# A change to a kernel

A Trainium2 kernel in Tile for eight cores. Each change is traced through the code before it is run; then its result is given, and at the end why.

## The inputs

From the reference program:

~~~python
kernel_name = 'mk_prb_d1_jaxref_r8_114a4e'
~~~

The reference program's inputs, by name, type and shape, before any split over the cores:

~~~text
L0_attn_x: bfloat16 [4, 512, 256]
L0_attn_wq: bfloat16 [256, 2048]
L0_attn_w_down: bfloat16 [256, 128]
L0_attn_w_up: bfloat16 [128, 4096]
L0_attn_wo: bfloat16 [2048, 256]
L0_ffn_gate_w: bfloat16 [8, 256]
L0_ffn_w1: bfloat16 [8, 256, 176]
L0_ffn_w2: bfloat16 [8, 176, 256]
L0_ffn_w3: bfloat16 [8, 256, 176]
L0_ffn_sw1: bfloat16 [256, 176]
L0_ffn_sw2: bfloat16 [176, 256]
L0_ffn_sw3: bfloat16 [256, 176]
~~~

## The kernel

This version passes the check below.

~~~python
import numpy as np
import ml_dtypes
import concourse.bass as bass
import concourse.tile as tile
from concourse import mybir
from concourse.masks import make_identity
from concourse.kernels.custom_comms.operand import get_peer_info
from concourse.libnrt import ArmIdentity
BF = mybir.dt.bfloat16
F32 = mybir.dt.float32
U32 = mybir.dt.uint32
ACTF = mybir.ActivationFunctionType
ALU = mybir.AluOpType
ET = mybir.EngineType
def input_shard_spec():
    return {
        "L0_attn_x": (("core_a", "core_b"), None, None),
        "L0_attn_wq": (None, "hbm"),
        "L0_attn_w_up": (None, "hbm"),
        "L0_attn_wo": ("hbm", None),
        "L0_ffn_w1": ("hbm", None, None),
        "L0_ffn_w3": ("hbm", None, None),
        "L0_ffn_w2": ("hbm", None, None),
        "L0_ffn_sw1": (None, "hbm"),
        "L0_ffn_sw3": (None, "hbm"),
        "L0_ffn_sw2": ("hbm", None),
    }
def rope_tables():
    inv = 1.0 / 10000.0 ** (np.arange(0, 128, 2, dtype=np.float32) / np.float32(128))
    ang = np.arange(512, dtype=np.float32)[:, None] * inv[None, :].astype(np.float32)
    cos = np.cos(ang).T
    sin = np.sin(ang).T
    cos = np.concatenate([cos, cos], 0).astype(ml_dtypes.bfloat16)
    sin = np.concatenate([sin, sin], 0).astype(ml_dtypes.bfloat16)
    return np.ascontiguousarray(np.stack([cos, sin, -sin], 1))
def kernel(tc, ins, outs):
    nc = tc.nc
    x = ins["L0_attn_x"]
    out = outs[0]
    pid = nc.vector.partition_id()
    cs_dram = nc.inline_tensor(rope_tables(), name="rope_cs")
    from contextlib import ExitStack
    with ExitStack() as st:
        cpool = st.enter_context(tc.sbuf_pool(name="const", bufs=1))
        wpool = st.enter_context(tc.sbuf_pool(name="weights", bufs=1))
        apool = st.enter_context(tc.sbuf_pool(name="acts", bufs=1))
        rpool = st.enter_context(tc.sbuf_pool(name="rope", bufs=2))
        ppool = st.enter_context(tc.sbuf_pool(name="probs", bufs=2))
        opool = st.enter_context(tc.sbuf_pool(name="onorm", bufs=3))
        psp = st.enter_context(tc.psum_pool(name="ps", bufs=8))
        def smt():
            return psp.tile([128, 512], F32, name="bank")
        x_sb = apool.tile([128, 4, 256], BF, name="x_sb")
        xv = x.rearrange("b (i p) d -> p (b i) d", p=128)
        nc.sync.dma_start(x_sb[:, 0:2, :], xv[:, 0:2, :])
        nc.scalar.dma_start(x_sb[:, 2:4, :], xv[:, 2:4, :])
        wd = wpool.tile([128, 2, 128], BF, name="wd")
        nc.sync.dma_start(wd[:], ins["L0_attn_w_down"].rearrange("(p k) c -> p k c", k=2))
        gw_sb = wpool.tile([8, 256], BF, name="gw_sb")
        nc.sync.dma_start(gw_sb[:], ins["L0_ffn_gate_w"][:, :])
        wup = wpool.tile([128, 8, 2, 128], BF, name="wup")
        nc.sync.dma_start(wup[:].rearrange("p h s c -> p (h s c)"), ins["L0_attn_w_up"][:, :])
        wq = wpool.tile([128, 2, 1024], BF, name="wq")
        nc.sync.dma_start(wq[:], ins["L0_attn_wq"].rearrange("(p k) c -> p k c", k=2))
        cs = wpool.tile([128, 3, 512], BF, name="cs")
        nc.sync.dma_start(cs[:], cs_dram[:, :, :])
        w1 = wpool.tile([128, 4, 2, 176], BF, name="w1")
        w3 = wpool.tile([128, 4, 2, 176], BF, name="w3")
        sw1 = wpool.tile([128, 2, 88], BF, name="sw1")
        sw3 = wpool.tile([128, 2, 88], BF, name="sw3")
        nc.sync.dma_start(w1[:], ins["L0_ffn_w1"].rearrange("e (p k) h -> p e k h", k=2))
        nc.sync.dma_start(w3[:], ins["L0_ffn_w3"].rearrange("e (p k) h -> p e k h", k=2))
        nc.sync.dma_start(sw1[:], ins["L0_ffn_sw1"].rearrange("(p k) h -> p k h", k=2))
        nc.sync.dma_start(sw3[:], ins["L0_ffn_sw3"].rearrange("(p k) h -> p k h", k=2))
        wo = wpool.tile([128, 8, 256], BF, name="wo")
        nc.sync.dma_start(wo[:], ins["L0_attn_wo"].rearrange("(h p) d -> p h d", p=128))
        w2 = wpool.tile([128, 7, 256], BF, name="w2")
        w2f = ins["L0_ffn_w2"].rearrange("e h d -> (e h) d")
        sw2 = ins["L0_ffn_sw2"]
        nc.gpsimd.memset(w2[:, 6, :], 0.0)
        nc.sync.dma_start(w2[:, 0:5, :], w2f[0:640, :].rearrange("(j p) d -> p j d", p=128))
        nc.sync.dma_start(w2[0:64, 5, :], w2f[640:704, :])
        nc.sync.dma_start(w2[64:128, 5, :], sw2[0:64, :])
        nc.sync.dma_start(w2[0:24, 6, :], sw2[64:88, :])
        scr = cpool.tile([128, 2], F32, name="scr")
        nc.vector.memset(scr[:], 1.0)
        nc.scalar.activation(scr[:, 0:1], scr[:, 1:2], ACTF.Sqrt)
        ident = cpool.tile([128, 128], BF, name="ident")
        make_identity(nc, ident[:])
        warm = cpool.tile([128, 512], BF, name="warm")
        nc.gpsimd.memset(warm[:], 0.0)
        wps = smt()
        def warmup(n):
            for _ in range(n):
                nc.tensor.matmul(wps[:], lhsT=warm[:, 0:128], rhs=warm[:], start=True, stop=True)
        warmup(3)
        ones = cpool.tile([128, 128], BF, name="ones")
        nc.vector.memset(ones[:], 1.0)
        iota8 = cpool.tile([128, 8], F32, name="iota8")
        nc.gpsimd.iota(iota8[:], pattern=[[1, 8]], base=0, channel_multiplier=0, allow_small_or_imprecise_dtypes=True)
        iown = cpool.tile([128, 4], F32, name="iown")
        nc.vector.tensor_copy(iown[:], iota8[:, bass.ds((pid % 2) * 4, 4)])
        ckv1 = apool.tile([128, 4, 129], BF, name="ckv1")
        nc.vector.memset(ckv1[:, :, 128:129], 1.0)
        def tr_x(src, dst, eng):
            v = src[:].rearrange("p i (d k) -> p i k d", k=2)
            for h in range(2):
                ps = smt()
                pb = ps[:].bitcast(BF)[:, 0:512].rearrange("p (k t) -> p k t", k=2)
                for i in range(2):
                    for k in range(2):
                        nc.tensor.transpose(pb[:, k, i * 128 : (i + 1) * 128], v[:, 2 * h + i, k, :], ident[:])
                eng[h](dst[:, :, h * 256 : h * 256 + 256], pb)
        xT = apool.tile([128, 2, 512], BF, name="xT")
        tr_x(x_sb, xT, [nc.scalar.copy, nc.scalar.copy])
        warmup(4)
        stats = apool.tile([128, 4, 6], F32, name="stats")
        mv = apool.tile([128, 4, 2], F32, name="mv")
        for i in range(4):
            nc.vector.bn_stats(stats[:, i, :], x_sb[:, i, :])
            nc.vector.bn_aggr(mv[:, i, :], stats[:, i, :])
        vare = apool.tile([128, 4], F32, name="vare")
        nc.vector.tensor_scalar(vare[:], mv[:, :, 1], 1e-5, None, ALU.add)
        sd = apool.tile([128, 4], F32, name="sd")
        nc.scalar.activation(sd[:], vare[:], ACTF.Sqrt)
        rstd = apool.tile([128, 4], F32, name="rstd")
        nc.vector.reciprocal(rstd[:], sd[:])
        xn = apool.tile([128, 4, 256], BF, name="xn")
        for i in range(4):
            nc.vector.tensor_scalar(xn[:, i, :], x_sb[:, i, :], mv[:, i, 0:1], rstd[:, i : i + 1], ALU.subtract, ALU.mult)
        scr2 = cpool.tile([128, 1], F32, name="scr2")
        nc.scalar.activation(scr2[:], sd[:, 0:1], ACTF.Exp, scale=-1.0)
        xnT = apool.tile([128, 2, 512], BF, name="xnT")
        tr_x(xn, xnT, [nc.vector.tensor_copy, nc.vector.tensor_copy])
        gwT = apool.tile([128, 2, 8], BF, name="gwT")
        gps = smt()
        gpb = gps[:].bitcast(BF)[:, 0:16].rearrange("p (k e) -> p k e", k=2)
        gv = gw_sb[:].rearrange("e (d k) -> e k d", k=2)
        for k in range(2):
            nc.tensor.transpose(gpb[:, k, :], gv[:, k, :], ident[0:8, 0:8])
        nc.vector.tensor_copy(gwT[:], gpb)
        lps = smt()
        for k in range(2):
            nc.tensor.matmul(lps[:, 32:40], lhsT=ones[:], rhs=gwT[:, k, :], start=(k == 0), stop=(k == 1))
        for i in range(4):
            for k in range(2):
                nc.tensor.matmul(
                    lps[:, i * 8 : i * 8 + 8], lhsT=xT[:, k, i * 128 : (i + 1) * 128], rhs=gwT[:, k, :], start=(k == 0), stop=(k == 1)
                )
        mG = apool.tile([128, 4, 8], F32, name="mG")
        nc.vector.tensor_tensor(
            mG[:], lps[:, 32:40].unsqueeze(1).to_broadcast([128, 4, 8]), mv[:, :, 0:1].to_broadcast([128, 4, 8]), ALU.mult
        )
        lg = apool.tile([128, 4, 8], F32, name="lg")
        nc.vector.tensor_tensor(lg[:], lps[:, 0:32].rearrange("p (i e) -> p i e", e=8), mG[:], ALU.subtract)
        lg2 = apool.tile([128, 4, 8], F32, name="lg2")
        nc.vector.tensor_tensor(lg2[:], lg[:], rstd[:].unsqueeze(2).to_broadcast([128, 4, 8]), ALU.mult)
        eg = apool.tile([128, 4, 8], F32, name="eg")
        nc.scalar.activation(eg[:], lg2[:], ACTF.Exp, scale=-1.0)
        nc.vector.tensor_scalar(eg[:], eg[:], 1.0, None, ALU.add)
        sg = apool.tile([128, 4, 8], F32, name="sg")
        nc.vector.reciprocal(sg[:], eg[:])
        mx = apool.tile([128, 4, 8], F32, name="mx")
        mi = apool.tile([128, 4, 8], U32, name="mi")
        for i in range(4):
            nc.vector.max(mx[:, i, :], sg[:, i, :])
            nc.vector.max_index(mi[:, i, :], mx[:, i, :], sg[:, i, :])
        mif = apool.tile([128, 4, 2], F32, name="mif")
        nc.vector.tensor_copy(mif[:], mi[:, :, 0:2])
        den = apool.tile([128, 4], F32, name="den")
        nc.vector.scalar_tensor_tensor(den[:], mx[:, :, 0], 1e-20, mx[:, :, 1], ALU.add, ALU.add)
        rden = apool.tile([128, 4], F32, name="rden")
        nc.vector.reciprocal(rden[:], den[:])
        wts = apool.tile([128, 4, 2], F32, name="wts")
        nc.vector.scalar_tensor_tensor(
            wts[:], mx[:, :, 0:2], 1.25, rden[:].unsqueeze(2).to_broadcast([128, 4, 2]), ALU.mult, ALU.mult
        )
        eq = apool.tile([128, 4, 2, 4], F32, name="eq")
        nc.vector.tensor_tensor(
            eq[:], iown[:].unsqueeze(1).unsqueeze(1).to_broadcast([128, 4, 2, 4]), mif[:].unsqueeze(3).to_broadcast([128, 4, 2, 4]), ALU.is_equal
        )
        nc.vector.tensor_tensor(eq[:], eq[:], wts[:].unsqueeze(3).to_broadcast([128, 4, 2, 4]), ALU.mult)
        cown = apool.tile([128, 4, 4], F32, name="cown")
        nc.vector.tensor_tensor(cown[:], eq[:, :, 0, :], eq[:, :, 1, :], ALU.add)
        ckvT = apool.tile([128, 512], BF, name="ckvT")
        ps = smt()
        for k in range(2):
            nc.tensor.matmul(ps[:], lhsT=wd[:, k, :], rhs=xnT[:, k, :], start=(k == 0), stop=(k == 1))
        nc.scalar.copy(ckvT[:], ps[:])
        wk = wpool.tile([128, 4, 2, 2, 64], BF, name="wk")
        for s in range(2):
            nc.gpsimd.tensor_copy(wk[:, :, s], wup[:, :, 0, :].rearrange("p (g a) (c s) -> p g s a c", g=4, s=2)[:, :, s])
        wqv = wq[:].rearrange("p k (g c s) -> p k g s c", g=4, s=2)
        cos_b = cs[:, 0:1, :].to_broadcast([128, 2, 512])
        sin_b = cs[:, 1:3, :]
        rot_all = apool.tile([128, 4, 2, 2, 512], BF, name="rot_all")
        kr_all = rot_all[:, :, 0]
        qr_all = rot_all[:, :, 1]
        def rope(g, w, mm):
            raw = rpool.tile([128, 2, 512], BF, name="raw", bufs=4)
            for h in range(2):
                ps = smt()
                mm(ps, h)
                nc.scalar.copy(raw[:, h, :], ps[:])
            A = rpool.tile([128, 2, 512], BF, name="A", bufs=3)
            B = rpool.tile([128, 2, 512], BF, name="B", bufs=3)
            nc.vector.tensor_tensor(A[:], raw[:], cos_b, ALU.mult)
            (nc.vector if g == 0 else nc.gpsimd).tensor_tensor(B[:], raw[:], sin_b, ALU.mult)
            nc.vector.tensor_tensor(rot_all[:, g, w], A[:], B[:, ::-1, :], ALU.add)
        def proj(g):
            def mmq(ps, h):
                for k in range(2):
                    nc.tensor.matmul(ps[:], lhsT=wqv[:, k, g, h, :], rhs=xnT[:, k, :], start=(k == 0), stop=(k == 1))
            def mmk(ps, h):
                nc.tensor.matmul(ps[:], lhsT=wk[:, g, h].rearrange("p a c -> p (a c)"), rhs=ckvT[:], start=True, stop=True)
            rope(g, 1, mmq)
            rope(g, 0, mmk)
        proj(0)
        ps = smt()
        cb = ps[:].bitcast(BF)[:, 0:512].rearrange("p (i c) -> p i c", c=128)
        for i in range(4):
            nc.tensor.transpose(cb[:, i, :], ckvT[:, i * 128 : (i + 1) * 128], ident[:])
        nc.scalar.copy(ckv1[:, :, 0:128], cb)
        gt = apool.tile([128, 4, 896], BF, name="gt")
        nc.gpsimd.memset(gt[:, :, 792:896], 0.0)
        def moe_up(i, c):
            segs = (0, 1) if c == 0 else (2, 3)
            ts = slice(i * 128, (i + 1) * 128)
            hu = []
            for wt, swt in ((w1, sw1), (w3, sw3)):
                ps = smt()
                hu.append(ps)
                for k in range(2):
                    nc.tensor.matmul(
                        ps[:, 0:352].rearrange("p (e h) -> p e h", e=2),
                        lhsT=xnT[:, k, ts],
                        rhs=wt[:, segs[0] : segs[0] + 2, k, :],
                        start=(k == 0),
                        stop=(k == 1),
                    )
                if c == 1:
                    for k in range(2):
                        nc.tensor.matmul(ps[:, 352:440], lhsT=xnT[:, k, ts], rhs=swt[:, k, :], start=(k == 0), stop=(k == 1))
            hps, ups = hu
            width = 352 if c == 0 else 440
            th = opool.tile([128, 440], F32, name="th", bufs=2)
            nc.scalar.activation(th[:, 0:width], hps[:, 0:width], ACTF.Tanh, scale=0.5)
            sl = opool.tile([128, 440], BF, name="sl")
            nc.vector.scalar_tensor_tensor(sl[:, 0:width], th[:, 0:width], 1.0, hps[:, 0:width], ALU.add, ALU.mult)
            for n, e in enumerate(segs):
                nc.vector.scalar_tensor_tensor(
                    gt[:, i, e * 176 : e * 176 + 176],
                    ups[:, n * 176 : n * 176 + 176],
                    cown[:, i, e : e + 1],
                    sl[:, n * 176 : n * 176 + 176],
                    ALU.mult,
                    ALU.mult,
                )
            if c == 1:
                nc.vector.scalar_tensor_tensor(gt[:, i, 704:792], ups[:, 352:440], 0.5, sl[:, 352:440], ALU.mult, ALU.mult)
        gT = apool.tile([128, 7, 512], BF, name="gT")
        def gtr(m):
            w = 128
            ps = smt()
            pb = ps[:].bitcast(BF)[:, 0:512]
            for i in range(4):
                nc.tensor.transpose(pb[0:w, i * 128 : (i + 1) * 128], gt[:, i, m * 128 : m * 128 + w], ident[:])
            (nc.scalar.copy if m % 2 or m > 3 else nc.vector.tensor_copy)(gT[0:w, m, :], pb[0:w, :])
        wvT = wpool.tile([128, 8, 128], BF, name="wvT")
        wvo = wpool.tile([128, 8, 256], BF, name="wvo")
        def wvo_tr():
            ps = smt()
            pb = ps[:].bitcast(BF).rearrange("p (h l) -> p h l", h=8)
            for h in range(8):
                nc.tensor.transpose(pb[:, h, :], wup[:, h, 1, :], ident[:])
            nc.vector.tensor_copy(wvT[:], pb)
        def wvo_mm(g):
            ps = smt()
            pv = ps[:].rearrange("p (b d) -> p b d", d=256)
            for h in range(2):
                nc.tensor.matmul(pv[:, h, :], lhsT=wvT[:, g * 2 + h, :], rhs=wo[:, g * 2 + h, :], start=True, stop=True)
            nc.scalar.copy(wvo[:, g * 2 : g * 2 + 2, :], pv)
        oT = apool.tile([128, 8, 512], BF, name="oT")
        ri_all = apool.tile([128, 4, 4, 2], F32, name="ri_all")
        SCALE = 128.0 ** -0.5
        pts = [None] * 4
        POFF = [0, 512, 1024, 896]
        def scores(g):
            pt = ppool.tile([128, 2, 1280], BF, name="pt")
            pts[g] = pt
            for js in ((0,), (1, 3), (2,)):
                scs = [smt(), smt()]
                o0 = POFF[js[0]]
                n = 0
                for j in js:
                    w = 512 - 128 * j
                    for s in range(2):
                        for a in range(2):
                            pr = slice(a * 64, a * 64 + 64)
                            nc.tensor.matmul(
                                scs[a][:, n : n + w],
                                lhsT=kr_all[pr, g, s, j * 128 : (j + 1) * 128],
                                rhs=qr_all[pr, g, s, j * 128 : 512],
                                start=(s == 0),
                                stop=(s == 1),
                            )
                    n += w
                for a in range(2):
                    nc.scalar.activation(pt[:, a, o0 : o0 + n], scs[a][:, 0:n], ACTF.Exp, scale=SCALE)
                for j in js:
                    dg = pt[:, :, POFF[j] : POFF[j] + 128]
                    nc.gpsimd.affine_select(dg, dg, pattern=[[0, 2], [1, 128]], compare_op=ALU.is_ge, fill=0.0, base=0, channel_multiplier=-1)
        def attv(g, i):
            pt = pts[g]
            av = smt()
            for a in range(2):
                for j in range(i + 1):
                    c0 = POFF[j] + (i - j) * 128
                    nc.tensor.matmul(
                        av[:, a * 129 : a * 129 + 129],
                        lhsT=pt[:, a, c0 : c0 + 128],
                        rhs=ckv1[:, j, :],
                        start=(j == 0),
                        stop=(j == i),
                    )
            avv = av[:, 0:258].rearrange("p (a c) -> p a c", c=129)
            ri = ri_all[:, g, i, :]
            nc.vector.reciprocal(ri, avv[:, :, 128])
            on = opool.tile([128, 2, 128], BF, name="on")
            nc.vector.tensor_tensor(on[:], avv[:, :, 0:128], ri.unsqueeze(2).to_broadcast([128, 2, 128]), ALU.mult)
            ab = av[:].bitcast(BF)[:, 768:1024].rearrange("p (a t) -> p a t", a=2)
            for a in range(2):
                nc.tensor.transpose(ab[:, a, :], on[:, a, :], ident[:])
            nc.scalar.copy(oT[:, 2 * g : 2 * g + 2, i * 128 : (i + 1) * 128], ab)
        base = apool.tile([128, 4, 256], F32, name="base")
        part = apool.tile([128, 4, 256], BF, name="part")
        pos = [None] * 4
        def out_a(i):
            po = smt()
            pos[i] = po
            ts = slice(i * 128, (i + 1) * 128)
            for m in range(7):
                w = 128
                nc.tensor.matmul(po[:, 0:256], lhsT=gT[0:w, m, ts], rhs=w2[0:w, m, :], start=(m == 0), stop=(m == 6))
        def out_base(i):
            nc.vector.scalar_tensor_tensor(base[:, i, :], x_sb[:, i, :], 0.5, pos[i][:, 0:256], ALU.mult, ALU.add)
        def out_b(i):
            po = smt()
            ts = slice(i * 128, (i + 1) * 128)
            for h in range(8):
                nc.tensor.matmul(po[:, 0:256], lhsT=oT[:, h, ts], rhs=wvo[:, h, :], start=(h == 0), stop=(h == 7))
            nc.vector.tensor_tensor(part[:, i, :], base[:, i, :], po[:, 0:256], ALU.add)
        def safe_attention():
            with tc.For_i(0, 4) as g:
                with tc.For_i(0, 4) as i:
                    ql = opool.tile([128, 2, 128], BF, name="ql")
                    nc.vector.tensor_copy(ql[:], qr_all[:, bass.ds(g, 1), :, bass.ds(i * 128, 128)].rearrange("p o s t -> p (o s) t"))
                    kl = opool.tile([128, 2, 512], BF, name="kl")
                    nc.vector.tensor_copy(kl[:], kr_all[:, bass.ds(g, 1), :, :].rearrange("p o s t -> p (o s) t"))
                    sc = smt()
                    av = smt()
                    for a in range(2):
                        pr = slice(a * 64, a * 64 + 64)
                        for s in range(2):
                            nc.tensor.matmul(
                                sc[:],
                                lhsT=ql[pr, s, :],
                                rhs=kl[pr, s, :],
                                start=(s == 0),
                                stop=(s == 1),
                            )
                        sf = rpool.tile([128, 512], F32, name="sf")
                        nc.vector.tensor_tensor(sf[:], sc[:], negm[:, bass.ds(384 - i * 128, 512)], ALU.add)
                        nm = opool.tile([128, 1], F32, name="nm")
                        nc.vector.reduce_max(nm[:], sf[:], axis=mybir.AxisListType.X)
                        nc.vector.tensor_scalar(nm[:], nm[:], -SCALE, None, ALU.mult)
                        pf = opool.tile([128, 512], BF, name="pf")
                        nc.scalar.activation(pf[:], sf[:], ACTF.Exp, bias=nm[:], scale=SCALE)
                        tb = sc[:].bitcast(BF)
                        for j in range(4):
                            nc.tensor.transpose(tb[:, j * 128 : (j + 1) * 128], pf[:, j * 128 : (j + 1) * 128], ident[:])
                        pT = opool.tile([128, 512], BF, name="pT")
                        nc.vector.tensor_copy(pT[:], tb[:, 0:512])
                        for j in range(4):
                            nc.tensor.matmul(
                                av[:, 0:129], lhsT=pT[:, j * 128 : (j + 1) * 128], rhs=ckv1[:, j, :], start=(j == 0), stop=(j == 3)
                            )
                        rs = opool.tile([128, 1], F32, name="rs")
                        nc.vector.reciprocal(rs[:], av[:, 128:129])
                        o1 = opool.tile([128, 128], BF, name="o1")
                        nc.vector.tensor_scalar(o1[:], av[:, 0:128], rs[:], None, ALU.mult)
                        ob = av[:].bitcast(BF)[:, 768:896]
                        nc.tensor.transpose(ob, o1[:], ident[:])
                        nc.vector.tensor_copy(oT[:, bass.ds(g * 2 + a, 1), bass.ds(i * 128, 128)].rearrange("p o t -> p (o t)"), ob)
        moe_up(0, 0)
        moe_up(0, 1)
        proj(1)
        scores(0)
        moe_up(1, 0)
        moe_up(1, 1)
        proj(2)
        wvo_tr()
        scores(1)
        for i in range(4):
            attv(0, i)
        moe_up(2, 0)
        moe_up(2, 1)
        proj(3)
        wvo_mm(0)
        wvo_mm(1)
        wvo_mm(2)
        wvo_mm(3)
        scores(2)
        for i in range(4):
            attv(1, i)
        moe_up(3, 0)
        moe_up(3, 1)
        scores(3)
        negm = cpool.tile([128, 896], F32, name="negm")
        nc.gpsimd.memset(negm[:], 0.0)
        nc.gpsimd.affine_select(negm[:], negm[:], pattern=[[-1, 896]], compare_op=ALU.is_ge, fill=-1e37, base=384, channel_multiplier=1)
        gtr(0)
        attv(2, 0)
        gtr(1)
        attv(2, 1)
        gtr(2)
        attv(2, 2)
        gtr(3)
        attv(2, 3)
        for i in range(4):
            attv(3, i)
        gtr(4)
        gtr(5)
        gtr(6)
        rif = ri_all[:].rearrange("p a b c -> p (a b c)")
        rcl = apool.tile([128, 32], F32, name="rcl")
        nc.vector.tensor_scalar(rcl[:], rif, 1e-25, 1e25, ALU.max, ALU.min)
        bad = apool.tile([128, 32], BF, name="bad")
        nc.vector.tensor_tensor(bad[:], rcl[:], rif, ALU.not_equal)
        bps = smt()
        nc.tensor.matmul(bps[0:1, 0:32], lhsT=ones[:, 0:1], rhs=bad[:], start=True, stop=True)
        flag = apool.tile([1, 1], mybir.dt.int32, name="flag")
        nc.vector.reduce_max(flag[:], bps[0:1, 0:32], axis=mybir.AxisListType.X)
        for i in range(4):
            out_a(i)
        with tc.manual_schedule(engines={ET.DVE}):
            unsafe = nc.values_load(flag[0:1, 0:1], min_val=0, max_val=128)
            with tc.If(unsafe > 0):
                safe_attention()
            for i in range(4):
                out_base(i)
            for i in range(4):
                out_b(i)
        recv = apool.tile([128, 8, 1024], BF, name="recv")
        fin = apool.tile([128, 4, 4, 256], BF, name="fin")
        outv = out.rearrange("b (i p) d -> p i b d", p=128)
        with tc.collective(replica_groups=[list(range(8))], shared_outs=[recv[:]], sems=4) as cc:
            sems = cc.sems
            by_logical = {ArmIdentity(k, n=128).logical: ArmIdentity(k, n=128) for k in range(128)}
            for arm in tc.SwitchCoreId([ET.Pool, ET.DVE, ET.SP], n=128):
                r = arm.logical % 8
                home = arm.logical - r
                if r == 0:
                    total = 0
                    for q in range(1, 8):
                        total += get_peer_info(by_logical[home + q].pa, arm.pa).peer_dma_mask.bit_count()
                    cc.wait_entry_barrier(synchronizes=[recv[:]])
                    rv = recv[:].rearrange("p (b s) c -> p s b c", s=2)
                    for i in range(4):
                        cs_ = slice(i * 256, i * 256 + 256)
                        cc.wait_inc(sems[i], total, acquire=[recv[:, :, cs_]])
                        nc.vector.tensor_tensor(fin[:, i, 0, :], part[:, i, :], recv[:, 1, cs_], ALU.add)
                        nc.vector.tensor_tensor(fin[:, i, 1, :], recv[:, 2, cs_], recv[:, 3, cs_], ALU.add)
                        nc.sync.dma_start(outv[:, i, 0:2], fin[:, i, 0:2])
                        nc.vector.tensor_tensor(fin[:, i, 2:4, :], rv[:, 0, 2:4, cs_], rv[:, 1, 2:4, cs_], ALU.add)
                        nc.sync.dma_start(outv[:, i, 2:4], fin[:, i, 2:4])
                else:
                    to = get_peer_info(arm.pa, by_logical[home].pa)
                    for i in range(4):
                        cc.remote_dma(
                            recv[:, r, i * 256 : i * 256 + 256],
                            part[:, i, :],
                            remote_sem=sems[i],
                            pid=to.peer_pid,
                            routing_id=to.peer_routing_id,
                            dma_engine_mask=to.peer_dma_mask,
                        )
~~~

## The check

Each version is built for the chip and then run in the instruction-level simulator with its race detector on. The run must end, and the outputs must be finite and agree with the reference within bounds. A version can fail by a data race, a semaphore race, a deadlock, NaN or inf, wrong values, a read of memory that it has not written, or a refusal by the build. The simulator fills memory that was never written with NaN and refuses most reads of bytes that still belong to an earlier tile. Tile gives a tile its slot at its first write; tiles of one tag take their slots in the order in which the code first writes them, while other ready work may be reordered; a deadlock over slots is found when the kernel is built. The race detector takes semaphore waits and drains, with what follows from them, as order. Queue order serves between TensorE's matmuls and transposes, except in the row-tile case below; on another engine it does not order a compute instruction's write after an earlier compute instruction's read, whatever the distance. It also counts as data races, when nothing orders them, two engines on one PSUM bank and 32-partition quadrant, reads included; two matmuls from different row tiles of one tiling mode into one bank and quadrant; and two Pool instructions in which different Q7 cores both read or both write the same 16 partitions, the cores being counted from each operand's start partition. A wait on an engine's compute instruction covers its earlier compute instructions. Most reads of SBUF or PSUM bytes last written under another tensor's name are refused, padding included.

## Change 1, to the kernel above

~~~diff
--- before.py
+++ after.py
@@ -47,9 +47,12 @@
         rpool = st.enter_context(tc.sbuf_pool(name="rope", bufs=2))
         ppool = st.enter_context(tc.sbuf_pool(name="probs", bufs=2))
         opool = st.enter_context(tc.sbuf_pool(name="onorm", bufs=3))
-        psp = st.enter_context(tc.psum_pool(name="ps", bufs=8))
+        psp = st.enter_context(tc.psum_pool(name="ps", bufs=4))
+        psm = st.enter_context(tc.psum_pool(name="psm", bufs=4))
         def smt():
             return psp.tile([128, 512], F32, name="bank")
+        def fill():
+            return psm.tile([128, 512], F32, name="fbank")
         x_sb = apool.tile([128, 4, 256], BF, name="x_sb")
         xv = x.rearrange("b (i p) d -> p (b i) d", p=128)
         nc.sync.dma_start(x_sb[:, 0:2, :], xv[:, 0:2, :])
@@ -228,7 +231,7 @@
             ts = slice(i * 128, (i + 1) * 128)
             hu = []
             for wt, swt in ((w1, sw1), (w3, sw3)):
-                ps = smt()
+                ps = fill()
                 hu.append(ps)
                 for k in range(2):
                     nc.tensor.matmul(
@@ -261,7 +264,7 @@
         gT = apool.tile([128, 7, 512], BF, name="gT")
         def gtr(m):
             w = 128
-            ps = smt()
+            ps = fill()
             pb = ps[:].bitcast(BF)[:, 0:512]
             for i in range(4):
                 nc.tensor.transpose(pb[0:w, i * 128 : (i + 1) * 128], gt[:, i, m * 128 : m * 128 + w], ident[:])
@@ -269,13 +272,13 @@
         wvT = wpool.tile([128, 8, 128], BF, name="wvT")
         wvo = wpool.tile([128, 8, 256], BF, name="wvo")
         def wvo_tr():
-            ps = smt()
+            ps = fill()
             pb = ps[:].bitcast(BF).rearrange("p (h l) -> p h l", h=8)
             for h in range(8):
                 nc.tensor.transpose(pb[:, h, :], wup[:, h, 1, :], ident[:])
             nc.vector.tensor_copy(wvT[:], pb)
         def wvo_mm(g):
-            ps = smt()
+            ps = fill()
             pv = ps[:].rearrange("p (b d) -> p b d", d=256)
             for h in range(2):
                 nc.tensor.matmul(pv[:, h, :], lhsT=wvT[:, g * 2 + h, :], rhs=wo[:, g * 2 + h, :], start=True, stop=True)
@@ -336,7 +339,7 @@
         part = apool.tile([128, 4, 256], BF, name="part")
         pos = [None] * 4
         def out_a(i):
-            po = smt()
+            po = smt() if i < 2 else fill()
             pos[i] = po
             ts = slice(i * 128, (i + 1) * 128)
             for m in range(7):
~~~

### Trace

1. The diff, in its order.
- Pools: `psp` goes from 8 to 4 buffers. A new PSUM pool `psm` has 4 buffers, with `fill()` returning `[128, 512]` F32 tiles named `fbank`.
- `moe_up`: the `hps` and `ups` tiles move to `fbank`, two per call.
- `gtr`: one transpose bank per call moves to `fbank`.
- `wvo_tr` and `wvo_mm`: one bank each moves to `fbank`.
- `out_a`: `po = smt() if i < 2 else fill()`, so pos[0] and pos[1] are in `bank`, pos[2] and pos[3] in `fbank`.

2. Space and names. A `[128, 512]` F32 tile is 2048 bytes per partition, one bank. The total is 4 + 4 = 8 banks, 16 KiB, which is what the Trainium skill's PSUM page gives per partition. `fill` and `psm` are defined ahead of every caller; `fill=0.0` in `affine_select` is a keyword and does not collide. The pool sum closes exactly at the limit, as it did with 8.

3. Can four `bank` slots starve at the start? `wps` takes slot 0 at `warmup(3)` and stays live until `warmup(4)`. Between them `tr_x(x_sb, ...)` writes two tiles, each emptied by `nc.scalar.copy`. That is at most three live. After `warmup(4)` come two tiles of the second `tr_x`, then `gps`, `lps`, the ckvT `ps`. `lps` stays until `lg` has been computed, and its readers need `mv` and `mG`, neither of which needs a further bank. So every slot empties through readers that depend only on earlier code.

4. Projections and scores. `rope` writes a bank, `nc.scalar.copy(raw[:, h, :], ps[:])` empties it; q and k of one group make four tiles, each independently releasable. In `scores`, `scs = [smt(), smt()]` needs two at once:
- Trip `(0,)` writes scs[0] and scs[1], and two Exp activations release them.
- Trip `(1, 3)` has widths 384 and 128, so n ends at 512: the bank is full and not exceeded.
- Trip `(2,)` has width 256.

Two of four slots per trip lets one trip overlap the next. `pt` has two buffers, so scores(2) waits for attv(0, ·), which precedes it in the code; `bank` tiles follow the same order. The `av` tiles of attv(0, ·) therefore get slots before those of scores(2), and no cycle closes.

5. Does slot reuse in `scores` put two row tiles in one bank? For a=0 the operands start at partition 0, for a=1 at 64, and each a owns its own bank inside a trip. If a later trip gives a bank from a=0 to a=1, the Exp read of the old tile lies between, and the new matmul waits for it. PE to ACT to PE is thus ordered by semaphores, not merely by the queue. `wps` is the one tile with no reader outside PE; its next owner comes from the second `tr_x`, full-height transposes, so queue order is enough.

6. `fbank` under `moe_up`. moe_up(0,0) takes two tiles, moe_up(0,1) the other two. A third call waits for readers of the earlier calls: Tanh, the `sl` product, the `gt` products on `ups`. Those need `cown`, `th`, `sl`; none needs a later `fbank` tile. Could a tile of one tag wait on a tile of the other in a ring? Take the earliest unissued instruction in code order: later tiles of its tag cannot hold a slot, and earlier tiles dead by that point have had all their accessors issued. A block needs four tiles live at once in code order ahead of a fifth. `fbank` never has more than two live: hps with ups, or pos[2] with pos[3].

7. `wvo_tr`, `wvo_mm` and `gtr`. `wvo_tr` fills all 1024 bf16 columns with eight 128-wide transposes before the copy. `wvo_mm` fills 2 × 256 fp32. `gtr` writes bf16 columns 0:512 and reads exactly those. `moe_up` reads 352 columns for c=0 and 440 for c=1, both written. No reader touches stale bytes of an earlier `fbank` owner. The `first_mm` groups in one bank run one after another: 0:352 completes both k trips before 352:440 starts, so clearing the bits costs nothing.

8. The tightest place: the tail. `bps` takes a `bank` slot and is released by the `reduce_max` into `flag`. out_a(0) and out_a(1) then hold two `bank` slots until `out_base`, which stands after `tc.If(unsafe > 0)`. Inside the branch, `sc = smt()` and `av = smt()` need two more: 2 + 2 = 4, exactly the pool. Four `out_a` tiles in `bank` would have left none; `if i < 2 else fill()` places the other two in `fbank`.

9. Might an older `bank` tile still be held at branch entry, where outside work cannot interleave? The last attv tiles end in `nc.scalar.copy(oT[:, 2 * g : ...], ab)`, and the branch writes `oT`, so it follows those copies. `bps` is read to make `flag`, which `values_load` needs. Score banks fed `pt`, hence attv, hence `oT`. Only pos[0] and pos[1] remain. The nested `For_i` bodies are traced once, so there is one `sc` and one `av`, both finished inside the trip: first i=0, middle i=2, last i=3 use the same pair. The count fits with nothing spare.

10. After the branch. The DVE order is out_base(0..3), then the adds of out_b(0..3). out_b(0) and out_b(1) can take the two slots that `sc` and `av` left; out_b(2) and out_b(3) take those released by out_base(0) and out_base(1), or by earlier adds. pos[2] and pos[3] may now be written after the branch, since their tag no longer orders them before `sc`; out_base(2) and out_base(3) still wait for their matmuls.

11. Engine conflicts. Each tile is a whole bank and live tiles never share one, so PE writing pos[2] while DVE reads pos[0] touches different banks. Operand kinds are unchanged: PE writes, ACT and DVE read, no Pool or DMA on `fbank`. The `part` and `recv` semaphores lie outside the diff, and the values computed are the same.

12. Weighing. No race or stale read was found. The riskiest access is the first write of `sc` and `av` with pos[0] and pos[1] held; `po = smt() if i < 2 else fill()` closes it at exactly four. The forecast is a pass, with slot deadlock in the branch as the remaining risk.

Verdict before the run: it passes the check (chance of passing: 88 in 100).

### Result

The version passed the check.

## Why change 1 passed

A near version deadlocked:

~~~text
concourse.bass_interp.DeadlockException: Deadlock detected!
Tile bank_1000 (needed by I-971, BassTileConditionalBlock from kernel.py::451) is waiting for a slot of tag 'bank' (without tag= or offset=, a tile's tag is its name) of pool 'ps' (bufs=4); all of that tag's slots are held by bank_923, bank_931, bank_939, bank_947.
If the tiles on a line above must be live at the same time, raise bufs= for their tag or give some of them another tag.
Core 0, ins I-1052, InstTensorScalarPtr from kernel.py::349 deadlocked waiting for instruction I-971, BassTileConditionalBlock from kernel.py::451 to start in instruction I-1052
[cut]
~~~

From that version to this one:

~~~diff
--- before.py
+++ after.py
@@ -340,5 +340,5 @@
         pos = [None] * 4
         def out_a(i):
-            po = smt()
+            po = smt() if i < 2 else fill()
             pos[i] = po
             ts = slice(i * 128, (i + 1) * 128)
~~~

The tightest place is the entry to `with tc.If(unsafe > 0)`. Tile schedules that block as one unit, and `safe_attention` needs two `bank` tiles in it, `sc` and `av`. `psp` now has `bufs=4`. The `out_a` tiles are read only by `out_base`, which stands after the block under `manual_schedule(engines={ET.DVE})`, so they cannot be released before it.

The near version has `po = smt()` for all four. Its message says the conditional block waits for `bank_1000` while `bank_923`, `bank_931`, `bank_939` and `bank_947` hold every slot. The names step by 8, which fits one tile and the seven matmuls of an `out_a`, and moving two `out_a` tiles to `fbank` removes the deadlock, so the holders are pos[0] to pos[3]. The reported `InstTensorScalarPtr` at line 349 is that of `out_base`, counted from line 340, `pos = [None] * 4`, and it waits for the block. So the block waits for slots whose readers wait for the block.

`po = smt() if i < 2 else fill()` leaves two held tiles plus `sc` and `av`, exactly 4; `fbank` holds the other two. With 8 slots the old kernel had 4 + 2 = 6 and room to spare.

Elsewhere every `bank` or `fbank` tile is emptied by a reader that needs no later slot, except `wps`, which has no reader and is free after its last warm-up matmul. The rule comes from the message and the code: tiles live together need that many slots of their tag.

On a chip. No chip run of this version is shown, and a pass in the simulator leaves that open.

The trace in hindsight. The forecast was right. Step 8 decided it: pos[0], pos[1], `sc` and `av` make 4, and four `out_a` tiles would leave none, which is what the near version's message shows. Step 9 rightly leaves no other holder at the branch.

One rested on a guess: step 5, "its next owner comes from the second `tr_x`". The first `tr_x` and `wps` use at most three of four slots, so a fourth is free and the code does not say which tile follows `wps`. Step 3 is loose in "every slot empties through readers": `wps` has none, as step 5 itself says, and its slot comes free after its last matmul, which changes nothing in the count. The pass settles the open doubt over slot deadlock in the branch.

To carry over. When a PSUM pool is split or shrunk, count per tag the tiles written before a conditional block whose readers are held after it, add the tiles the block itself needs, and compare the sum with `bufs`.
